# A change to a kernel

A Trainium2 kernel in raw Bass. Each change is traced through the code before it is run; then its result is given, and at the end why.

## The inputs

From the reference program:

~~~python
kernel_name = 'mk_vit_tower_d2_tok_img1024_r4_3e6fa6'
~~~

The reference program's inputs, by name, type and shape:

~~~text
x: float32 [16, 3, 112, 112]
L0_tok_W: float32 [256, 768]
L0_attn_Wq: float32 [256, 256]
L0_attn_Wk: float32 [256, 256]
L0_attn_Wv: float32 [256, 256]
L0_attn_Wb: float32 [256, 4]
L0_attn_conv_q: float32 [4, 256]
L0_attn_conv_k: float32 [4, 256]
L0_attn_conv_v: float32 [4, 256]
L0_attn_g_rms: float32 [64]
L0_attn_Wo: float32 [256, 256]
L0_attn_ln_g: float32 [256]
L0_attn_ln_b: float32 [256]
L0_ffn_wr: float32 [256, 8]
L0_ffn_br: float32 [8]
L0_ffn_w1: float32 [8, 256, 1024]
L0_ffn_b1: float32 [8, 1024]
L0_ffn_w2: float32 [8, 1024, 256]
L0_ffn_b2: float32 [8, 256]
L1_attn_norm_in_w: float32 [256]
L1_attn_conv_w: float32 [256, 1, 4]
L1_attn_conv_b: float32 [256]
L1_attn_q_w: float32 [256, 1024]
L1_attn_k_w: float32 [256, 1024]
L1_attn_v_w: float32 [256, 1024]
L1_attn_out_w: float32 [1024, 256]
L1_attn_alpha_w: float32 [256, 1024]
L1_attn_alpha_b: float32 [1024]
L1_attn_beta_w: float32 [256, 16]
L1_attn_beta_b: float32 [16]
L1_attn_head_norm_w: float32 [16, 64]
L1_attn_u1_w: float32 [256, 64]
L1_attn_u1_b: float32 [64]
L1_attn_u2_w: float32 [64, 256]
L1_attn_u2_b: float32 [256]
L1_attn_ff_norm_w: float32 [256]
L1_attn_ff_w1: float32 [256, 1024]
L1_attn_ff_w3: float32 [256, 1024]
L1_attn_ff_w2: float32 [1024, 256]
L1_ffn_w1: float32 [1024, 256]
L1_ffn_b1: float32 [1024]
L1_ffn_w2: float32 [256, 1024]
L1_ffn_b2: float32 [256]
~~~

## The kernel

This version passes the check below. Parts that the changes do not touch are left out, as marked.

~~~python
import concourse.bass as bass
from concourse import mybir
from contextlib import ExitStack
F32 = mybir.dt.float32
BF16 = mybir.dt.bfloat16
I32 = mybir.dt.int32
E4M3 = mybir.dt.float8e4
E5M10 = mybir.dt.float16
ALU = mybir.AluOpType
ACT = mybir.ActivationFunctionType
AX = mybir.AxisListType
P = 128
B, T, TP = 16, 49, 64
D, KT = 256, 2
BP, HB = B // 2, B // 2
HN = HB * T
PATCH, PK = 768, 6
E, FF, FT = 8, 1024, 8
H0, H1, DH = 4, 16, 64
TAPS = 4
LEVELS = (1, 2, 4, 8, 16, 32)
LAG = 3
# ... lines 23 to 28 stand in the diff
                  ("u1_b", 1), ("u2_b", 2), ("ff_norm", 2), ("ffn_b1", 8), ("ffn_b2", 2)):
    PAR[_name] = (_at, _n)
# ... lines 31 to 33 left out
for _name, _n in (("mean", P), ("pick", 62), ("ident", P), ("tie", E), ("eps5", 1), ("eps6", 1),
                  ("ones", P), ("upto_rows", P), ("valid", 1), ("first", 1), ("second", 1), ("pad_rows", B // 2), ("sizes", 7), ("tiles", 14)):
    CON[_name] = (_at, _n)
# ... lines 37 to 43 stand in the diff
def tower(nc, patches, tok_w, qkv0_w, wo0, small_w, moe_w1, moe_w2, moe_b1, moe_b2, rows, params, consts, masks,
          qka_w, v_w, out_w, u2_w, ff_w13, ff_w2, ffn_w1, ffn_w2, out):
    ctx = ExitStack()
    with ctx:
        def sb(name, cols, dt=F32):
            return ctx.enter_context(nc.sbuf_tensor(name, [P, cols], dt))
        def sem(name):
            return ctx.enter_context(nc.semaphore(name))
# ... lines 52 to 62 left out
        XC, SQ = WK[:, 0:2], WK[:, 2:4]
        sd = sb("sd", 2 * HN)[:, :].rearrange("p (n b t) -> p n b t", n=2, b=HB)
# ... lines 65 to 71 stand in the diff
        cmp = sb("cmp", NT * E)
        place = sb("place", 2 * BP + NT, I32)
        scatter_row, gather_row, tile_expert = place[:, 0:BP], place[:, BP:2 * BP], place[:, 2 * BP:]
        by_expert = nc.dram_tensor("by_expert", [NT * P + BP * P, D], F32, kind="Internal").ap()
# ... lines 76 to 78 left out
        def at(off, n):
            assert off + n <= AR, (off, n)
            return arena[:, off:off + n]
        PS = ctx.enter_context(nc.psum_tensor("PS", [P, 8, 512], F32))
        def bank(i, p=slice(0, P)):
            return PS[p, i, 0:HN].rearrange("p (b t) -> p b t", b=HB)
        def c(name):
            return con[:, CON[name][0]:CON[name][0] + CON[name][1]]
# ... lines 87 to 94 left out
        def over(x, k):
            return x.unsqueeze(1).broadcast_to([x.shape[0], k] + list(x.shape[1:]))
# ... lines 97 to 99 left out
        u1 = small[:, 56:184].rearrange("p (k n) -> p k n", k=2)
        br_rows, bb_rows = row[:, 0:8], row[:, 8:24]
# ... lines 102 to 108 stand in the diff
        OT0 = at(8288 + 2048, KT * B * T).rearrange("p (k b t) -> p k b t", k=KT, b=B)
        KQ = at(13280, 4 * B * TP).rearrange("p (g c b t) -> p g c b t", g=2, c=2, b=B)
        VF = at(17376, 2 * B * TP).rearrange("p (g b t) -> p g b t", g=2, b=B)
        NS0 = at(28704, BL * 4 * BL)
        U0 = at(31300, H0 * BP * T).rearrange("p (h b t) -> p h b t", h=H0, b=BP)
        W0 = at(19424, BP * D).rearrange("p (b n) -> p b n", b=BP)
# ... lines 115 to 121 stand in the diff
        YG = at(8288, BP * D).rearrange("p (b n) -> p b n", b=BP)
        NW = 4
# ... lines 124 to 129 left out
        AP1 = at(0, H1 * BP * 2 * T).rearrange("p (h b c t) -> p h b c t", h=H1, b=BP, c=2)
        A1, PT1 = AP1[:, :, :, 0], AP1[:, :, :, 1]
# ... lines 132 to 138 stand in the diff
        big = B * TP
# ... lines 140 to 145 stand in the diff
        GW = [at(S0 + 12800 + i * KT * 3 * P, KT * 3 * P).rearrange("p (k c n) -> p k c n", k=KT, c=3) for i in range(2)]
        FW13 = at(S0, KT * 2 * 1024).rearrange("p (k c n) -> p k c n", k=KT, c=2)
# ... lines 148 to 167 left out
        class Norm:
# ... lines 169 to 172 left out
            def __init__(self, src, dst, eps, center=True):
                self.src, self.dst, self.eps, self.center = src, dst, eps, center
                self.v, self.vc = Norm.count, Norm.centres
                Norm.count += 2
                Norm.centres += 2 * center
# ... lines 178 to 232 left out
            def dve(self, dve):
                self.dve_center(dve)
                self.dve_invert(dve)
                for n in range(2):
                    nc.vector.tensor_tensor(half(self.dst, n), half(XC, n), over(self.spread(dve, n), KT),
                                            ALU.mult).then_inc(self.s["done"], 1)
        def conv(dve, dst, src, name, c0, bias, s, base):
            nc.vector.tensor_scalar(dst, src[:, :, 3:52], pcol(name, c0 + 3), bias, ALU.mult,
                                    *(() if bias is None else (ALU.add,))).then_inc(s, 1)
            for i, j in enumerate((2, 1, 0)):
                dve.wait_ge(s, base + i + 1)
                nc.vector.scalar_tensor_tensor(dst, src[:, :, j:j + T], pcol(name, c0 + j), dst,
                                               ALU.mult, ALU.add).then_inc(s, 1)
# ... lines 246 to 269 stand in the diff
                            y_done=nh // 2, y_turned=nh, y_kept=nh, proj_mm=nh // 2)
            def wait(self, eng, name, value):
                eng.wait_ge(self.s[name], self.before.get(name, 0) + value)
# ... lines 273 to 302 stand in the diff
                                            ss[:, 2 * m_:2 * m_ + 2].rearrange("p b t -> p (b t)"), c("ident"))
# ... lines 304 to 311 stand in the diff
                    self.wait(pe, "rows_in", g - 3)
                for r in range(4):
                    m = nc.tensor.transpose(PS[0:self.S, g % 4, r * P:(r + 1) * P],
                                            self.Am[:, :, 1 + 4 * g + r], c("ident"))
                m.then_inc(self.s["turned_in"], 1)
            def dve_lengths(self, dve):
                S = self.S
                r = root[:, 0:2 * S].rearrange("p (k n) -> p k n", k=2)
                self.wait(dve, "rooted", 2)
                steps = [] if self.root_add is None else [
                    lambda: nc.vector.tensor_scalar(r, r, self.root_add, None, ALU.add)]
                steps += [
                    lambda: nc.vector.scalar_tensor_tensor(q_eps[:, 0:S], r[:, 0], self.eps, r[:, 0],
# ... lines 325 to 331 stand in the diff
                    step().then_inc(self.s["lengths"], 1)
            def dve_cols(self, dve, bank_):
                self.wait(dve, "cols_turned", 1)
                nc.vector.tensor_copy(
                    sys_cols[0:self.S].rearrange("p k c t -> p (k c) t"),
                    PS[0:self.S, bank_, 0:2 * P].rearrange("p (n t) -> p n t", t=TP)[:, :, 0:2 * BL]) \
                    .then_inc(self.s["lengths"], 1)
# ... lines 339 to 345 stand in the diff
                    t = 1 + 4 * g
                    k = t // BL
                    self.wait(dve, "turned_in", g + 1)
                    nc.vector.tensor_tensor(
# ... lines 350 to 361 stand in the diff
                    if i:
                        self.wait(dve, "step", 2 * i)
                    nc.vector.tensor_tensor(
                        tmp, self.NS4[:, i + 1:BL, :, i:i + 1].broadcast_to([S, n, 4, i + 1]),
                        self.TS4[:, i:i + 1, :, 0:i + 1].broadcast_to([S, n, 4, i + 1]), ALU.mult) \
                        .then_inc(self.s["step"], 1)
# ... lines 368 to 384 stand in the diff
                self.wait(act, "sums_turned", 1)
                for i in range(2):
                    nc.scalar.activation(
                        root[:, i * S:(i + 1) * S].rearrange("p (h n m) -> p n m h", h=self.nh, n=2),
                        PS[:, bank_, :].rearrange("p (m k n h) -> p k n m h", m=4, k=2, n=2)[:, i, :, :, 0:self.nh],
                        ACT.Sqrt, bias=self.root_bias).then_inc(self.s["rooted"], 1)
            def act_out(self, act):
                S = self.S
                self.wait(act, "turned_in", self.NGI)
                nc.scalar.activation(self.Am, self.Am, ACT.Copy, scale=c("first")).then_inc(self.s["a_masked"], 1)
                for g in range(self.NGO):
                    self.wait(act, "turned_out", g + 1)
                    for k, name in enumerate(("first", "second")):
                        n = min(4, (BL, T - BL)[k] - 4 * g)
# ... lines 399 to 405 stand in the diff
            def part(self, cc, n=T):
                return slice(TP * cc, TP * cc + n)
            def kept(self, eng, what, h):
                if h >= 0:
                    self.wait(eng, f"{what}_{('even', 'odd')[h % 2]}", h // 2 + 1)
            def pe_apply(self, pe):
                self.wait(pe, "u_kept", self.NU)
                self.wait(pe, "a_masked", 1)
# ... lines 414 to 531 left out
            def dve_apply(self, dve):
                for i in range(1, self.nh + 9):
                    h = i - 1
                    if h < self.nh:
                        self.wait(dve, "z_mm", h + 1)
                        if h >= 2:
# ... lines 538 to 544 stand in the diff
                    h = i - 5
# ... lines 546 to 560 left out
            def dve_scale(self, dve, j):
# ... lines 562 to 566 left out
                nc.vector.tensor_tensor(y, y, self.sums(y_var, j).unsqueeze(3).broadcast_to([P, BP, 2, DH]),
                                        ALU.mult).then_inc(self.s["y_done"], 1)
        tok_mm, tok_kept = sem("tok_mm"), sem("tok_kept")
        ln_a = Norm(H, X, "eps5")
        proj0, proj0_kept = sem("proj0"), sem("proj0_kept")
        beta0_mm, beta0_kept = sem("beta0_mm"), sem("beta0_kept")
        conv0, silu0 = sem("conv0"), sem("silu0")
# ... lines 574 to 580 stand in the diff
        aff, res0 = sem("ln_affine"), sem("residual0")
        ln_c = Norm(H, X, "eps5")
        sc_mm, sc_step, ranks_mm, x_turned, x_kept, cleared, scattered = [sem("route_" + x) for x in (
# ... lines 584 to 590 stand in the diff
        ln_d = Norm(H, X, "eps5")
        rms_in = Norm(X, None, "eps6", center=False)
# ... lines 593 to 601 stand in the diff
        rms_ff = Norm(X, None, "eps6", center=False)
        rff = sem("rms_ff_out")
        ff_mm, ff_silu, ff_g, ff_down, ff_res = [sem("ff_" + x) for x in ("mm", "silu", "gated", "down", "res")]
        ln_e = Norm(H, X, "eps5")
        wq_kept, bq_step, l_mm, l_quant, l_down, l_kept, fin = [
            sem("ffn_" + x) for x in ("wq", "bq", "mm", "quantized", "down", "kept", "fin")]
# ... lines 608 to 625 left out
        TURNED = 7 * (FT // 2 - 1) + LAG + 2
        unit = {}
        for _tau in range(N_STEPS):
            for _x in range(2):
                if at_step(_x, _tau) is not None:
                    unit[at_step(_x, _tau)] = len(unit)
# ... lines 632 to 639 stand in the diff
                moving_of[_g, _k + (_k > 0)] = len(moving_of)
# ... lines 641 to 647 left out
        piece = {(0, _u): _u for _u in range(6)}
# ... lines 649 to 652 left out
        summed = {}
# ... lines 654 to 712 left out
        def _(sp):
# ... lines 714 to 723 left out
            sp.dma_start(by_expert[0:NT * P].rearrange("(j p) n -> p j n", p=P),
                         ZR.rearrange("p (j n) -> p j n", j=NT)).then_inc(cleared, 16)
            for g in range(2):
                sp.dma_start(GW[g], qka_w[g]).then_inc(g_loaded[g % 2], 16)
            sp.wait_ge(sc_step, N_ROUTE)
            sp.wait_ge(cleared, 16)
            def load_expert(j):
                e = sp.value_load(tile_expert[0:1, j:j + 1], min_val=0, max_val=E - 1)
                for dst, src in ((MW1[j % NW], moe_w1), (MB1[j % NW], moe_b1), (MW2[j % NW], moe_w2),
# ... lines 733 to 751 stand in the diff
            for g in range(2, FT):
                sp.wait_ge(g_mm, piece[g - 2, 5] + 1)
                sp.dma_start(GW[g % 2], qka_w[g]).then_inc(g_loaded[g % 2], 16)
            sp.dma_start(OW, out_w).then_inc(loads["out_w"], 16)
            delta1.wait(sp, "out_mm", H1)
            sp.dma_start(FW13, ff_w13).then_inc(loads["ff13"], 16)
            sp.dma_start(FW2, ff_w2).then_inc(loads["ff2"], 16)
            sp.dma_start(LW1, ffn_w1).then_inc(loads["ffn1"], 16)
            sp.dma_start(LW2, ffn_w2).then_inc(loads["ffn2"], 16)
# ... lines 761 to 765 left out
            sp.wait_ge(out_stored, 64)
        @block.gpsimd
        def _(pool):
# ... lines 769 to 772 left out
                nc.gpsimd.memset(x, 0.0).then_inc(zeroed, 1)
# ... lines 774 to 780 stand in the diff
                pool.wait_ge(x_kept, b + 1)
                pool.indirect_dma_start(by_expert, bass.IndirectOffsetOnAxis(scatter_row[:, b:b + 1], 0),
                                        XTOK[:, b], None).then_inc(scattered, 16)
            for i in range(2):
                pool.wait_ge(stored[i], 16 * NT // 2)
            for b in range(BP):
                pool.indirect_dma_start(YG[:, b], None, answers,
                                        bass.IndirectOffsetOnAxis(gather_row[:, b:b + 1], 0)) \
# ... lines 789 to 805 stand in the diff
                if h == 32:
                    nc.gpsimd.tensor_tensor(K[:, :, 0:1], K[:, :, 0:1], ends[:, :, 16:17], ALU.mult).then_inc(lv_keys, 1)
# ... lines 808 to 812 left out
                    older, end = older[:, :, :, 0], end[:, :, :, 0]
# ... lines 814 to 821 stand in the diff
            pool.wait_ge(silu1, 2)
            for tau in range(N_STEPS):
# ... lines 824 to 835 stand in the diff
            for u in range(4):
                act.wait_ge(tok_mm, u + 1)
                nc.scalar.activation(half(H[:, u // 2], u % 2), bank(u), ACT.Copy).then_inc(tok_kept, 1)
            ln_a.act(act)
            act.wait_ge(zeroed, 2)
            for u in range(12):
                act.wait_ge(proj0, u + 1)
                nc.scalar.activation(CV[:, u // 2, HB * (u % 2):HB * (u % 2) + HB, 3:52], bank(4 + u % 4),
                                     ACT.Copy).then_inc(proj0_kept, 1)
# ... lines 845 to 880 left out
            def keep_piece(g, u):
                cc, n = u // 2, u % 2
                dst = (KQ_SET[g % NSET][:, 1], K_SET[g % NSET], DECAY_SET[g % NSET])[cc]
                src = bank(piece[g, u] % 3)
# ... lines 885 to 892 left out
                if cc < 2:
                    nc.scalar.activation(half(dst, n), src, ACT.Copy).then_inc(g_copied, 1)
                    nc.scalar.activation(half(WK[:, 2 * (g % 2) + cc], n), src, ACT.Square).then_inc(g_kept, 1)
                else:
                    nc.scalar.activation(half(dst, n), src, ACT.Sigmoid, bias=pcol("alpha_b", g)).then_inc(g_kept, 1)
            def keep_level(g, k):
                pb = 4 + 2 * (g % 2)
                act.wait_ge(lv_mm, unit[g, k] + 1)
                src = PS[:, pb:pb + 2, :].rearrange("p h (m s) -> p h m s", s=32)
# ... lines 902 to 908 stand in the diff
                        m = nc.scalar.activation(dst[o:o + 33, :, :, 33:T], src[o:o + 33, :, :, 16:32], ACT.Copy)
                m.then_inc(lv_act, 1)
            for u in range(6):
                keep_piece(0, u)
            for tau in range(N_STEPS):
# ... lines 914 to 922 stand in the diff
                if tau == TURNED:
                    delta1.act_roots(act, 3)
            for n in range(2):
                act.wait_ge(gate_mm, n + 1)
                nc.scalar.activation(sd[0:DH, n], bank(5 + n, slice(0, DH)), ACT.Silu,
                                     bias=pcol("u1_b", 0, slice(0, DH))).then_inc(gate_act, 1)
# ... lines 929 to 957 left out
        def _(pe):
# ... lines 959 to 1006 left out
            for u in range(4):
                g, q_ = u // 2, u % 2
# ... lines 1009 to 1047 left out
                m = nc.tensor.matmul(PS[:, 5, i * BP * E:(i + 1) * BP * E], c(name),
                                     sc[:, 3].rearrange("p b e -> p (b e)"), start=True, stop=True)
# ... lines 1050 to 1060 stand in the diff
                pe.wait_ge(xt_kept, j + 1)
                if j >= 2:
                    pe.wait_ge(gelu, FT * (j - 1))
# ... lines 1064 to 1094 left out
                    m = nc.tensor.transpose(PS[:, 4 + b % 4, k * P:(k + 1) * P], YG[:, b, k * P:(k + 1) * P], c("ident"))
# ... lines 1096 to 1115 left out
            def lengths(g):
# ... lines 1117 to 1122 left out
            def small(g, k):
                K, moving = K_SET[g % NSET], KQ_SET[g % NSET]
                pb = 4 + 2 * (g % 2)
                if k == 0:
                    pe.wait_ge(g_kept, piece[g, 3] + 1)
# ... lines 1128 to 1142 stand in the diff
                        for b in (2 * pair, 2 * pair + 1):
                            o = PS[TP * (b % 2):TP * (b % 2) + T, pb + hd]
# ... lines 1145 to 1165 left out
            for tau in range(N_STEPS):
                for x in range(2):
# ... lines 1168 to 1174 left out
                    if tau >= 7 * (FT // 2 - 1) + LAG:
                        pe.wait_ge(g_kept, len(piece))
# ... lines 1177 to 1179 left out
                    delta1.pe_sums(pe, 3)
                if tau == TURNED + 3:
# ... lines 1182 to 1190 stand in the diff
                    m = nc.tensor.matmul(bank(5 + n, slice(0, DH)), u1[:, k], half(X[:, k], n),
                                         start=(k == 0), stop=(k == KT - 1))
# ... lines 1193 to 1197 left out
            delta1.wait(pe, "rows_in", delta1.NGI)
# ... lines 1199 to 1253 left out
        def _(dve):
# ... lines 1255 to 1263 left out
                conv(dve, dst0[j][:, :, 0:T], CV[:, j], taps[j // 2], TAPS * (j % 2), None, conv0, 4 * j)
            dve.wait_ge(qk_sum, 1)
# ... lines 1266 to 1275 stand in the diff
                src = PS[:, 2 * (u % 2):2 * (u % 2) + 2, 0:8 * T].rearrange("p h (b c t) -> p h b c t", b=4, c=2)
                for cc, (dst, name) in enumerate(((A0, "strict"), (PT0, "upto"))):
# ... lines 1278 to 1331 left out
            nc.vector.tensor_tensor(beta_tok[:, :].rearrange("p (h b) -> p h b", h=H1),
                                    PS[:, 0, 0:P].rearrange("p (b h) -> p h b", h=H1),
                                    bb_rows.unsqueeze(2).broadcast_to([P, H1, BP]), ALU.add).then_inc(b1_added, 1)
            dve.wait_ge(b1_kept, 1)
            dve.wait_ge(zeroed, 10)
# ... lines 1337 to 1346 stand in the diff
                src = PS[:, pb:pb + 2, 0:HN].rearrange("p h (b t) -> p h b t", b=BP)
                mk = mask("diag").unsqueeze(1).unsqueeze(1).broadcast_to([P, 2, BP, T])
                nc.vector.copy_predicated(PT1[:, 2 * g:2 * g + 2], mk, src).then_inc(lv_kept, 1)
            def keep_level(g, k):
                pb, h = 4 + 2 * (g % 2), LEVELS[k - 1]
                dve.wait_ge(lv_mm, unit[g, k] + 1)
                src = PS[:, pb:pb + 2, :].rearrange("p h (m s) -> p (h m) s", s=32)[:, :, 0:NSLOT]
                src = src.rearrange("p m (n i) -> p m n i", i=h)
# ... lines 1355 to 1364 stand in the diff
                moving, ends = KQ_SET[g % NSET], DECAY_SET[g % NSET]
                dve.wait_ge(lv_mm, unit[g, k - 1] + 1)
                if k >= 3:
                    dve.wait_ge(lv_ends, ends_of[g, k - 1] + 1)
                if h == 32:
                    v = moving[:, :, :, 33:T]
                    nc.vector.tensor_tensor(v, v, over(ends[:, :, 32:33].broadcast_to([P, B, 16]), 2),
                                            ALU.mult).then_inc(lv_moving, 1)
# ... lines 1373 to 1375 left out
                else:
# ... lines 1377 to 1380 left out
                    m.then_inc(lv_moving, 1)
            for tau in range(N_STEPS):
                for x in range(2):
                    if at_step(x, tau) is None:
                        continue
# ... lines 1386 to 1393 stand in the diff
                if tau == TURNED - 1:
                    dve.wait_ge(g_sum, FT)
# ... lines 1396 to 1446 left out
def _constants(np):
# ... lines 1448 to 1467 left out
    def mput(name, f, toks):
        for i in range(T):
            for s, t in enumerate(toks):
                m[i, MASK[name][0] + s] = m[TP + i, MASK[name][0] + s] = f(i, t)
# ... lines 1472 to 1478 stand in the diff
def kernel(**inputs):
# ... lines 1480 to 1528 left out
~~~

## The check

Each version is built for the chip and then run in the instruction-level simulator with its race detector on. The run must end, and the outputs must be finite and agree with the reference within bounds. A version can fail by a data race, a semaphore race, a deadlock, NaN or inf, wrong values, a read of memory that it has not written, or a refusal by the build. The simulator fills memory that was never written with NaN and refuses most reads of bytes that still belong to an earlier tile. The race detector takes semaphore waits and drains, with what follows from them, as order. Queue order serves between TensorE's matmuls and transposes, except in the row-tile case below; on another engine it does not order a compute instruction's write after an earlier compute instruction's read, whatever the distance. It also counts as data races, when nothing orders them, two engines on one PSUM bank and 32-partition quadrant, reads included; two matmuls from different row tiles of one tiling mode into one bank and quadrant; and two Pool instructions in which different Q7 cores both read or both write the same 16 partitions, the cores being counted from each operand's start partition. A wait on an engine's compute instruction covers its earlier compute instructions. Most reads of SBUF or PSUM bytes last written under another tensor's name are refused, padding included.

## Change 1, to the kernel above

~~~diff
--- before.py
+++ after.py
@@ -23,6 +23,7 @@
 NT = 14
 BL = 25
 NSLOT = 24
+ROW, SYS = 136, 32
 PAR, _at = {}, 0
 for _name, _n in (("convq", 8), ("convk", 8), ("convv", 8), ("g_rms", 1), ("ln_g", 2), ("ln_b", 2),
                   ("norm_in", 2), ("conv_w", 8), ("conv_b", 2), ("alpha_b", 8), ("head_norm", 8),
@@ -37,7 +38,7 @@
     _at += _n
 NCON = _at
 MASK, _at = {}, 0
-for _name, _n in [("strict", T), ("upto", T), ("diag", T)] + [(f"level{h}", NSLOT) for h in LEVELS[:4]]:
+for _name, _n in [("strict", T), ("upto", T), ("diag", T)] + [(f"level{h}", NSLOT) for h in LEVELS[:3]]:
     MASK[_name] = (_at, _n)
     _at += _n
 NMASK = _at
@@ -65,7 +66,7 @@
         ss = sb("ss", B * TP)[:, :].rearrange("p (b t) -> p b t", b=B)
         sys_cols = sb("sys_cols", 2 * 2 * 2 * BL)[:, :].rearrange("p (k c t) -> p k c t", k=2, c=2)
         root = sb("root", 2 * P)
-        inv_k, beta_k, beta_2, q_eps, y_var = [sb(x, P) for x in ("inv_k", "beta_k", "beta_2", "q_eps", "y_var")]
+        inv_k, beta_k, beta_kk, q_eps, y_var = [sb(x, P) for x in ("inv_k", "beta_k", "beta_kk", "q_eps", "y_var")]
         beta_tok = sb("beta_tok", P)
         sc = sb("sc", 7 * BP * E)[:, :].rearrange("p (s b e) -> p s b e", s=7, b=BP)
         scm = sb("scm", 6 * BP)[:, :].rearrange("p (s b) -> p s b", s=6)
@@ -102,7 +103,7 @@
         XP = at(0, PK * B * T).rearrange("p (k n) -> p k n", k=PK)
         TW = at(4704, PK * D).rearrange("p (k n) -> p k n", k=PK)
         QW = at(6240, KT * 3 * D).rearrange("p (k n) -> p k n", k=KT)
-        TS0, TX0 = at(0, BL * 4 * BL), at(2500, BL * P)
+        TS0 = at(0, BL * ROW)
         WO0 = at(7776, KT * D).rearrange("p (k n) -> p k n", k=KT)
         CV = at(8288, 6 * B * 52).rearrange("p (j b t) -> p j b t", j=6, b=B)
         D0 = at(8288, H0 * BP * DH).rearrange("p (h b v) -> p h b v", h=H0, b=BP)
@@ -115,7 +116,7 @@
         A0 = at(21472, H0 * BP * T).rearrange("p (h b t) -> p h b t", h=H0, b=BP)
         PT0 = at(23040, H0 * BP * T).rearrange("p (h b t) -> p h b t", h=H0, b=BP)
         XTOK = at(0, BP * D).rearrange("p (b n) -> p b n", b=BP)
-        XS = at(4096, 3 * D).rearrange("p (s n) -> p s n", s=3)
+        XS = at(19648, NT * D).rearrange("p (s n) -> p s n", s=NT)
         XT = at(4864, 2 * KT * P).rearrange("p (s k n) -> p s k n", s=2, k=KT)
         G = at(5376, 2 * FT * P).rearrange("p (s f n) -> p s f n", s=2, f=FT)
         YS = at(7424, 2 * D).rearrange("p (s n) -> p s n", s=2)
@@ -132,7 +133,7 @@
         W1 = at(12544, BP * H1 * DH).rearrange("p (b n) -> p b n", b=BP)
         OT1 = at(0, FT * B * T).rearrange("p (k b t) -> p k b t", k=FT, b=B)
         S0 = 12544 + 8192
-        NS1, TS1, TX1 = at(S0, BL * 4 * BL), at(S0 + 2500, BL * 4 * BL), at(S0 + 5000, BL * P)
+        NS1, TS1 = at(S0, BL * 4 * BL), at(S0 + 2500, BL * ROW)
         U1 = at(S0 + 8200, H1 * BP * T).rearrange("p (h b t) -> p h b t", h=H1, b=BP)
         D1 = at(S0, H1 * BP * DH).rearrange("p (h b v) -> p h b v", h=H1, b=BP)
         XP1 = at(S0, KT * B * 52).rearrange("p (k b t) -> p k b t", k=KT, b=B)
@@ -140,6 +141,7 @@
         NSET, BT = 4, B * T
         K_SET = [at(S0 + 4 * BT * i, BT).rearrange("p (b t) -> p b t", b=B) for i in range(NSET)]
         KQ_SET = [at(S0 + 4 * BT * i + BT, 2 * BT).rearrange("p (c b t) -> p c b t", c=2, b=B) for i in range(NSET)]
+        FIRST_SET = [at(S0 + 4 * BT * i, 3 * BT).rearrange("p (x n) -> p x n", x=3)[:, 0:3:2] for i in range(NSET)]
         DECAY_SET = [at(S0 + 4 * BT * i + 3 * BT, BT).rearrange("p (b t) -> p b t", b=B) for i in range(NSET)]
         VW = at(S0 + 10752, KT * 1024).rearrange("p (k n) -> p k n", k=KT)
         OW = at(S0 + 8200 + 6272, FT * D).rearrange("p (f n) -> p f n", f=FT)
@@ -246,24 +248,25 @@
         class Delta:
             s = {n: sem("delta_" + n) for n in (
                 "sums_turned", "rooted", "lengths", "cols_turned", "turned_in", "a_masked", "rows_in", "unit",
-                "step", "scaled", "turned_out", "u_kept", "d1_mm", "d1_kept", "z_mm", "z_kept", "w_kept",
+                "step", "turned_out", "u_kept", "d1_mm", "d1_kept", "z_mm", "z_kept", "w_kept",
                 "delta_mm", "delta_even", "delta_odd", "out_mm", "out_even", "out_odd",
                 "squared", "y_step", "y_rooted", "y_inv", "y_done", "y_turned", "y_kept", "proj_mm")}
-            def __init__(self, before, nh, A, PT, W, U, DL, OT, NS, TS, TX, root_bias, root_add, eps, gain, OW):
+            def __init__(self, before, nh, A, PT, W, U, DL, OT, NS, TS, root_bias, root_add, eps, gain, OW):
                 self.nh, self.S = nh, nh * BP
                 self.A, self.PT, self.W, self.U, self.D, self.OT, self.OW = A, PT, W, U, DL, OT, OW
                 self.root_bias, self.root_add, self.eps, self.gain = root_bias, root_add, eps, gain
-                self.NSf, self.TSf, self.TXf = NS[0:self.S], TS[0:self.S], TX[0:self.S]
-                self.NS, self.TS = [x.rearrange("p (t c i) -> p t c i", t=BL, c=2) for x in (self.NSf, self.TSf)]
-                self.NS4, self.TS4 = [x.rearrange("p (t s j) -> p t s j", t=BL, s=4) for x in (self.NSf, self.TSf)]
-                self.TX = self.TXf.rearrange("p (t c i) -> p t c i", t=BL, c=2)
+                self.NSf, self.TSf = NS[0:self.S], TS[0:self.S]
+                self.NS = self.NSf.rearrange("p (t c i) -> p t c i", t=BL, c=2)
+                self.NS4 = self.NSf.rearrange("p (t s j) -> p t s j", t=BL, s=4)
+                self.TS4 = self.TSf.rearrange("p (t x) -> p t x", x=ROW)[:, :, 0:4 * SYS] \
+                    .rearrange("p t (s j) -> p t s j", s=4)
                 self.Am = A.rearrange("p h b t -> p (h b) t")
                 self.Um = U.rearrange("p h b t -> p (h b) t")
                 self.before = before.totals() if before else {}
             def totals(self):
                 nh = self.nh
-                return dict(sums_turned=1, rooted=2, lengths=self.n_lengths + 1, cols_turned=1, turned_in=self.NGI, a_masked=1,
-                            rows_in=self.NGI + 1, unit=9, step=2 * (BL - 1), scaled=2 * self.NGO,
+                return dict(sums_turned=1, rooted=2, lengths=self.n_lengths + 2, cols_turned=1, turned_in=self.NGI, a_masked=1,
+                            rows_in=self.NGI, unit=2, step=2 * (BL - 1),
                             turned_out=self.NGO, u_kept=self.NU, d1_mm=nh, d1_kept=nh, z_mm=nh,
                             z_kept=nh, w_kept=nh, delta_mm=nh, delta_even=nh // 2, delta_odd=nh // 2, out_mm=nh,
                             out_even=nh // 2, out_odd=nh // 2, squared=nh // 2, y_step=nh, y_rooted=nh // 2, y_inv=nh // 2,
@@ -273,30 +276,17 @@
             NGI = (T - 1) // 4
             NGO = -(-BL // 4)
             ZT = [work[:, 1024 + 512 * i:1536 + 512 * i].rearrange("p (b v) -> p b v", b=BP) for i in range(2)]
-            def pool(self, pool):
-                for x in (self.TSf, self.NS[:, BL - 1, :, BL:2 * BL], self.TX[:, :, :, 2 * BL:TP], *self.ZT):
+            def pool_clear(self, pool):
+                for x in (self.TSf, self.NS[:, BL - 1, :, BL:2 * BL]):
                     nc.gpsimd.memset(x, 0.0).then_inc(self.s["unit"], 1)
-                self.wait(pool, "unit", 5)
-                for s_ in range(4):
-                    nc.gpsimd.memset(self.TSf[:, s_ * BL::4 * BL + 1], 1.0).then_inc(self.s["unit"], 1)
-                for g in range(self.NGO):
-                    t = slice(4 * g, min(4 * g + 4, BL))
-                    n = t.stop - t.start
-                    self.wait(pool, "step", 2 * (t.stop - 1))
-                    if g == 0:
-                        self.wait(pool, "lengths", self.n_lengths + 1)
-                    for k in range(2):
-                        nc.gpsimd.tensor_tensor(
-                            self.TX[:, t, :, k * BL:(k + 1) * BL], self.TS[:, t, :, k * BL:(k + 1) * BL],
-                            sys_cols[0:self.S, 1, :, k * BL + t.start:k * BL + t.stop].rearrange("p c t -> p t c")
-                            .unsqueeze(3).broadcast_to([self.S, n, 2, BL]), ALU.mult).then_inc(self.s["scaled"], 1)
+            def pool_apply(self, pool):
                 for h in range(self.nh):
                     self.wait(pool, "z_kept", h + 1)
                     w = self.W[:, :, h * DH:(h + 1) * DH]
                     nc.gpsimd.tensor_tensor(w, w, self.ZT[h % 2], ALU.subtract).then_inc(self.s["w_kept"], 1)
             @property
             def n_lengths(self):
-                return 4 + (self.root_add is not None)
+                return 5 + (self.root_add is not None)
             def pe_sums(self, pe, bank_):
                 for m_ in range(4):
                     m = nc.tensor.transpose(PS[:, bank_, m_ * P:(m_ + 1) * P],
@@ -304,8 +294,8 @@
                 m.then_inc(self.s["sums_turned"], 1)
             def pe_cols(self, pe, bank_):
                 self.wait(pe, "lengths", self.n_lengths)
-                nc.tensor.transpose(PS[0:self.S, bank_, 0:P], beta_k[:, 0:self.S], c("ident"))
-                nc.tensor.transpose(PS[0:self.S, bank_, P:2 * P], inv_k[:, 0:self.S], c("ident")) \
+                nc.tensor.transpose(PS[0:self.S, bank_, 0:P], beta_kk[:, 0:self.S], c("ident"))
+                nc.tensor.transpose(PS[0:self.S, bank_, P:2 * P], beta_k[:, 0:self.S], c("ident")) \
                     .then_inc(self.s["cols_turned"], 1)
             def pe_rows(self, pe, g):
                 if g >= 4:
@@ -325,7 +315,8 @@
                                                            ALU.mult, ALU.mult),
                     lambda: nc.vector.reciprocal(inv_k[:, 0:S], r[:, 1]),
                     lambda: nc.vector.tensor_tensor(beta_k[:, 0:S], beta_tok[:, 0:S], inv_k[:, 0:S], ALU.mult),
-                    lambda: nc.vector.tensor_scalar(beta_2[:, 0:S], beta_k[:, 0:S], c("second"), None, ALU.mult)]
+                    lambda: nc.vector.tensor_tensor(beta_kk[:, 0:S], beta_k[:, 0:S], inv_k[:, 0:S], ALU.mult),
+                    lambda: nc.vector.tensor_scalar(inv_k[:, 0:S], inv_k[:, 0:S], c("second"), None, ALU.mult)]
                 for i, step in enumerate(steps):
                     if i:
                         self.wait(dve, "lengths", i)
@@ -339,7 +330,6 @@
             def dve_solve(self, dve):
                 S = self.S
                 self.wait(dve, "lengths", self.n_lengths + 1)
-                self.wait(dve, "unit", 9)
                 bt = sys_cols[0:S, 0].rearrange("p c t -> p t c").unsqueeze(3)
                 nj = BL - 1
                 for g in range(self.NGI):
@@ -350,12 +340,11 @@
                         self.NS[:, t - BL * k:t - BL * k + 4, :, BL * k:BL * k + nj],
                         PS[0:S, g % 4, :].rearrange("p (r c i) -> p r c i", r=4, c=2)[:, :, :, BL * k:BL * k + nj],
                         bt[:, t:t + 4].broadcast_to([S, 4, 2, nj]), ALU.mult).then_inc(self.s["rows_in"], 1)
+                self.wait(dve, "unit", 2)
+                nc.vector.tensor_copy(self.diagonal, sys_cols[0:S, 1].rearrange("p c (k j) -> p (c k) j", k=2)) \
+                    .then_inc(self.s["lengths"], 1)
                 self.wait(dve, "rows_in", self.NGI)
-                ns = self.NS4[:, 1:BL, :, 0:nj]
-                ik = sys_cols[0:S, 1].rearrange("p c (k j) -> p (c k) j", k=2)[:, :, 0:nj]
-                nc.vector.tensor_tensor(ns, ns, ik.unsqueeze(1).broadcast_to([S, BL - 1, 4, nj]),
-                                        ALU.mult).then_inc(self.s["rows_in"], 1)
-                self.wait(dve, "rows_in", self.NGI + 1)
+                self.wait(dve, "lengths", self.n_lengths + 2)
                 for i in range(BL - 1):
                     n = BL - 1 - i
                     tmp = work[0:S, 0:n * 4 * (i + 1)].rearrange("p (t s j) -> p t s j", t=n, s=4)
@@ -368,17 +357,24 @@
                     self.wait(dve, "step", 2 * i + 1)
                     rows_ = self.TS4[:, i + 1:BL, :, 0:i + 1]
                     nc.vector.tensor_tensor(rows_, rows_, tmp, ALU.subtract).then_inc(self.s["step"], 1)
+            @property
+            def diagonal(self):
+                x = self.TSf
+                return bass.AP(x.tensor, x.offset, [x.ap[0], [SYS, 4], [ROW + 1, BL]])
+            def window(self, t, k):
+                o = t * ROW + k * (SYS - BL)
+                return self.TSf[:, o:o + P]
             def pe_out(self, pe):
                 S = self.S
                 for g in range(self.NGO):
                     rows_ = min(4, BL - 4 * g)
-                    self.wait(pe, "scaled", 2 * (g + 1))
-                    if g >= 4:
-                        self.wait(pe, "u_kept", 2 * (g - 3))
-                    for r in range(rows_):
-                        m = nc.tensor.transpose(
-                            PS[:, g % 4, r * S:(r + 1) * S],
-                            self.TXf[:, (4 * g + r) * P:(4 * g + r + 1) * P], c("ident")[0:S, 0:S])
+                    self.wait(pe, "step", 2 * (4 * g + rows_ - 1))
+                    if g >= 2:
+                        self.wait(pe, "u_kept", 2 * (g - 1))
+                    for k in range(2):
+                        for r in range(rows_):
+                            m = nc.tensor.transpose(PS[:, 2 * (g % 2) + k, r * S:(r + 1) * S],
+                                                    self.window(4 * g + r, k), c("ident")[0:S, 0:S])
                     m.then_inc(self.s["turned_out"], 1)
             def act_roots(self, act, bank_):
                 S = self.S
@@ -399,7 +395,7 @@
                         if n > 0:
                             m = nc.scalar.activation(
                                 self.Um[:, :, k * BL + 4 * g:k * BL + 4 * g + n],
-                                PS[:, g % 4, 0:n * S].rearrange("p (r s) -> p s r", r=n),
+                                PS[:, 2 * (g % 2) + k, 0:n * S].rearrange("p (r s) -> p s r", r=n),
                                 ACT.Copy, scale=c(name))
                             m.then_inc(self.s["u_kept"], 1)
             NU = 2 * NGO - 1
@@ -538,7 +534,7 @@
                             self.wait(dve, "w_kept", h - 1)
                         nc.vector.tensor_tensor(
                             self.ZT[h % 2], PS[:, 2 + h % 2, :].rearrange("p (b v) -> p b v", b=BP),
-                            beta_2[:, h * BP:(h + 1) * BP].unsqueeze(2).broadcast_to([P, BP, DH]),
+                            inv_k[:, h * BP:(h + 1) * BP].unsqueeze(2).broadcast_to([P, BP, DH]),
                             ALU.mult).then_inc(self.s["z_kept"], 1)
                     if 3 <= i < self.nh + 3 and (i - 3) % 2:
                         self.keep_delta(dve, nc.vector.tensor_copy, i - 3)
@@ -574,7 +570,7 @@
         qk_sq, qk_sum, qk_done = [sem("qk0_" + x) for x in ("squared", "summed", "kept")]
         v0_turned, v0_kept = sem("v0_turned"), sem("v0_kept")
         pairs0_mm, pairs0_kept = sem("pairs0_mm"), sem("pairs0_kept")
-        delta0 = Delta(None, H0, A0, PT0, W0, U0, D0, OT0, NS0, TS0, TX0, c("eps6"), None, 1e-5,
+        delta0 = Delta(None, H0, A0, PT0, W0, U0, D0, OT0, NS0, TS0, c("eps6"), None, 1e-5,
                        lambda j: pcol("g_rms"), WO0)
         wo_kept = sem("wo_kept")
         ln_b = Norm(Y, Y, "eps5")
@@ -584,7 +580,7 @@
             "scores", "step", "ranks", "turned", "x_kept", "cleared", "scattered")]
         gathered = [sem(f"answers_gathered{i}") for i in range(BP // 2)]
         stored = [sem(f"answers_stored{i}") for i in range(2)]
-        xs_loaded = [sem(f"rows_loaded{i}") for i in range(3)]
+        xs_loaded = [sem(f"rows_loaded{i}") for i in range(NT)]
         xt_mm, xt_kept, up_mm, gelu, down_mm, y_kept, y_turned, moe_res = [
             sem("moe_" + x) for x in ("rows_turned", "rows_kept", "up", "gelu", "down", "kept",
                                       "turned", "res")]
@@ -593,9 +589,9 @@
         cvw, conv1, silu1 = sem("conv1_in"), sem("conv1"), sem("silu1")
         b1_mm, b1_added, b1_kept, v1_mm, v1_kept = sem("beta1_mm"), sem("beta1_added"), sem("beta1_kept"), sem("v1_mm"), sem("v1_kept")
         g_mm, g_copied, g_kept, g_sum, ss_kept = [sem("g_" + x) for x in ("mm", "copied", "kept", "summed", "sums_kept")]
-        lv_mm, lv_kept, lv_act, lv_moving, lv_keys, lv_ends, lv_first = [
-            sem("level_" + x) for x in ("mm", "kept", "kept_act", "moving", "keys", "ends", "first_keys")]
-        delta1 = Delta(delta0, H1, A1, PT1, W1, U1, D1, OT1, NS1, TS1, TX1, 0.0, 1e-6, 1e-6,
+        lv_mm, lv_kept, lv_act, lv_moving, lv_keys, lv_ends = [
+            sem("level_" + x) for x in ("mm", "kept", "kept_act", "moving", "keys", "ends")]
+        delta1 = Delta(delta0, H1, A1, PT1, W1, U1, D1, OT1, NS1, TS1, 0.0, 1e-6, 1e-6,
                        lambda j: pcol("head_norm", j), OW)
         gate_mm, gate_act = sem("gate_mm"), sem("gate_act")
         ow_kept = sem("ow_kept")
@@ -632,8 +628,8 @@
         order = list(unit)
         def place_of(part):
             return {gk: i for i, gk in enumerate([gk for gk in order if part(*gk)])}
-        kept_by_dve = place_of(lambda g, k: k <= 4)
-        kept_by_act = place_of(lambda g, k: k >= 5)
+        kept_by_dve = place_of(lambda g, k: k <= 3)
+        kept_by_act = place_of(lambda g, k: k >= 4)
         moving_of = {}
         for _g, _k in order:
             if _k == 0 or 1 <= _k <= 5:
@@ -733,19 +729,19 @@
                                  (MB2[j % NW], moe_b2)):
                     sp.dma_start(dst, one(src[bass.ds(e, 1)])).then_inc(w_loaded[j % NW], 16)
             def load_rows(j):
-                sp.dma_start(XS[:, j % 3], by_expert[j * P:(j + 1) * P, :]).then_inc(xs_loaded[j % 3], 16)
+                sp.dma_start(XS[:, j], by_expert[j * P:(j + 1) * P, :]).then_inc(xs_loaded[j], 16)
             load_expert(0)
             sp.wait_ge(scattered, 16 * BP)
             for j in range(3):
                 load_rows(j)
-            for j in range(1, NW):
+            load_expert(1)
+            for j in range(3, NT):
+                load_rows(j)
+            for j in range(2, NW):
                 load_expert(j)
             for j in range(NT):
                 sp.wait_ge(y_kept, j + 1)
                 sp.dma_start(answers[j * P:(j + 1) * P, :], YS[:, j % 2]).then_inc(stored[j % 2], 16)
-                if j + 3 < NT:
-                    sp.wait_ge(xt_mm, j + 1)
-                    load_rows(j + 3)
                 if j + NW < NT:
                     load_expert(j + NW)
             sp.dma_start(VW, v_w).then_inc(loads["v1"], 16)
@@ -774,7 +770,8 @@
             pool.wait_ge(proj0, 12)
             pool.wait_ge(cleared, 16)
             pool.wait_ge(qk_sum, 1)
-            delta0.pool(pool)
+            delta0.pool_clear(pool)
+            delta0.pool_apply(pool)
             pool.wait_ge(sc_step, N_ROUTE)
             pool.wait_ge(cleared, 16)
             for b in range(BP):
@@ -789,17 +786,13 @@
                     .then_inc(gathered[b // 2], 16)
             pool.wait_ge(moe_res, BP)
             nc.gpsimd.memset(at(0, H1 * BP * 2 * T), 0.0).then_inc(zeroed, 1)
-            def first_keys(g):
-                pool.wait_ge(g_kept, piece[g, 5] + 1)
-                nc.gpsimd.tensor_tensor(KQ_SET[g % NSET][:, 0], K_SET[g % NSET], DECAY_SET[g % NSET], ALU.mult) \
-                    .then_inc(lv_first, 1)
             def older_keys(g, k):
                 h = LEVELS[k - 1]
                 q = h // 2
                 K, ends = K_SET[g % NSET], DECAY_SET[g % NSET]
                 pool.wait_ge(lv_mm, unit[g, k - 1] + 1)
                 if k == 2:
-                    pool.wait_ge(lv_first, summed[g] + 1)
+                    pool.wait_ge(lv_moving, moving_of[g, 0] + 1)
                 if k >= 3:
                     pool.wait_ge(lv_ends, ends_of[g, k - 1] + 1)
                     pool.wait_ge(lv_keys, keys_of[g, k - 1] + 1)
@@ -814,8 +807,6 @@
                 else:
                     end = end.broadcast_to([P, B, n, q])
                 nc.gpsimd.tensor_tensor(older, older, end, ALU.mult).then_inc(lv_keys, 1)
-                if k == 2:
-                    pool.wait_ge(lv_moving, moving_of[g, 0] + 1)
                 pool.wait_ge(lv_keys, keys_of[g, k] + 1)
                 e0, e1 = eb[:, :, :, 0, q - 1], eb[:, :, :, 1, q - 1]
                 nc.gpsimd.tensor_tensor(e1, e1, e0, ALU.mult).then_inc(lv_ends, 1)
@@ -824,12 +815,12 @@
                 for x in range(2):
                     if at_step(x, tau) is not None:
                         g, k = at_step(x, tau)
-                        if k == 0:
-                            first_keys(g)
                         if 1 <= k <= 5:
                             older_keys(g, k + 1)
-            pool.wait_ge(lv_mm, len(order))
-            delta1.pool(pool)
+                if tau == TURNED:
+                    pool.wait_ge(lv_mm, unit[FT - NSET + 1, 6] + 1)
+                    delta1.pool_clear(pool)
+            delta1.pool_apply(pool)
         @block.scalar
         def _(act):
             act.wait_ge(loads["consts"], 96)
@@ -902,7 +893,11 @@
                 dst = AP1[:, 2 * g:2 * g + 2].rearrange("p h b c t -> p h (b c) t")
                 for cc in range(2):
                     o = TP * cc
-                    if k == 6:
+                    if k == 4:
+                        for n in range(3):
+                            m = nc.scalar.activation(dst[o:o + 9 + 16 * n, :, :, 9 + 16 * n:17 + 16 * n],
+                                                     src[o:o + 9 + 16 * n, :, :, 8 * n:8 * n + 8], ACT.Copy)
+                    elif k == 6:
                         m = nc.scalar.activation(dst[o:o + 17, :, :, 17:T], src[o:o + 17], ACT.Copy)
                     else:
                         nc.scalar.activation(dst[o:o + 1, :, :, 1:17], src[o:o + 1, :, :, 0:16], ACT.Copy)
@@ -914,9 +909,9 @@
                 for x in range(2):
                     if at_step(x, tau) is not None:
                         g, k = at_step(x, tau)
-                        if k == 6:
-                            act.wait_ge(lv_act, kept_by_act[g, 5] + 1)
                         if k >= 5:
+                            act.wait_ge(lv_act, kept_by_act[g, k - 1] + 1)
+                        if k >= 4:
                             keep_level(g, k)
                     for g, u in pieces(x, tau):
                         keep_piece(g, u)
@@ -1050,11 +1045,11 @@
             m.then_inc(ranks_mm, 1)
             pe.wait_ge(x_kept, BP)
             def turn(j):
-                pe.wait_ge(xs_loaded[j % 3], 16 * (j // 3 + 1))
+                pe.wait_ge(xs_loaded[j], 16)
                 if j >= 2:
                     pe.wait_ge(xt_kept, j - 1)
                 for k in range(KT):
-                    m = nc.tensor.transpose(PS[:, j % 2, k * P:(k + 1) * P], XS[:, j % 3, k * P:(k + 1) * P], c("ident"))
+                    m = nc.tensor.transpose(PS[:, j % 2, k * P:(k + 1) * P], XS[:, j, k * P:(k + 1) * P], c("ident"))
                 m.then_inc(xt_mm, 1)
             def up(j):
                 pe.wait_ge(w_loaded[j % NW], 64 * (j // NW + 1))
@@ -1128,15 +1123,14 @@
                     if g >= 2:
                         pe.wait_ge(lv_act, kept_by_act[g - 2, 6] + 1)
                 elif k == 1:
-                    pe.wait_ge(lv_first, summed[g] + 1)
                     pe.wait_ge(lv_moving, moving_of[g, 0] + 1)
                 else:
                     pe.wait_ge(lv_moving, moving_of[g, k] + 1)
                     pe.wait_ge(lv_keys, keys_of[g, k] + 1)
-                if 1 <= k <= 5:
+                if 1 <= k <= 4:
                     pe.wait_ge(lv_kept, kept_by_dve[g, k - 1] + 1)
-                if k == 6:
-                    pe.wait_ge(lv_act, kept_by_act[g, 5] + 1)
+                if k >= 5:
+                    pe.wait_ge(lv_act, kept_by_act[g, k - 1] + 1)
                 for pair in range(BP):
                     for hd in range(2):
                         r = slice(DH * hd, DH * hd + DH)
@@ -1182,9 +1176,10 @@
                     delta1.wait(pe, "rooted", 2)
                     delta1.pe_cols(pe, 3)
             pe.wait_ge(lv_kept, len(kept_by_dve))
-            pe.wait_ge(lv_act, len(kept_by_act))
-            delta1.wait(pe, "lengths", delta1.n_lengths + 1)
+            pe.wait_ge(lv_act, len(kept_by_act) - 1)
             for g in range(delta1.NGI):
+                if g == 4:
+                    pe.wait_ge(lv_act, len(kept_by_act))
                 delta1.pe_rows(pe, g)
             for n in range(2):
                 for k in range(KT):
@@ -1266,10 +1261,7 @@
             nc.vector.tensor_copy(ss[:, 0:HB, 0:T], bank(4)).then_inc(qk_done, 1)
             for b in range(BP):
                 dve.wait_ge(v0_turned, b + 1)
-                bt = beta_tok[:, 0:H0 * BP].rearrange("p (h b) -> p h b", h=H0)[:, :, b:b + 1]
-                nc.vector.tensor_tensor(W0[:, b].rearrange("p (h v) -> p h v", h=H0),
-                                        PS[:, b % 4, 0:D].rearrange("p (h v) -> p h v", h=H0),
-                                        bt.broadcast_to([P, H0, DH]), ALU.mult).then_inc(v0_kept, 1)
+                nc.vector.tensor_copy(W0[:, b], PS[:, b % 4, 0:D]).then_inc(v0_kept, 1)
             for u in range(4):
                 g, q_ = u // 2, u % 2
                 dve.wait_ge(pairs0_mm, u + 1)
@@ -1337,10 +1329,7 @@
             for u in range(2 * BP):
                 b, n = u // 2, u % 2
                 dve.wait_ge(v1_mm, u + 1)
-                bt = beta_tok[:, :].rearrange("p (h b) -> p h b", h=H1)[:, 8 * n:8 * n + 8, b:b + 1]
-                nc.vector.tensor_tensor(W1[:, b, n * 512:(n + 1) * 512].rearrange("p (h v) -> p h v", h=8),
-                                        PS[:, 4 + u % 4, :].rearrange("p (h v) -> p h v", h=8),
-                                        bt.broadcast_to([P, 8, DH]), ALU.mult).then_inc(v1_kept, 1)
+                nc.vector.tensor_copy(W1[:, b, n * 512:(n + 1) * 512], PS[:, 4 + u % 4, :]).then_inc(v1_kept, 1)
             def keep_diagonal(g):
                 pb = 4 + 2 * (g % 2)
                 dve.wait_ge(lv_mm, unit[g, 0] + 1)
@@ -1355,10 +1344,11 @@
                 mk = over(mask(f"level{h}").rearrange("p (n i) -> p n i", i=h), 32)
                 dst = blocks(AP1[:, 2 * g:2 * g + 2].rearrange("p h b c t -> p (h b c) t"), h)[:, :, :, 1]
                 nc.vector.copy_predicated(dst, mk, src).then_inc(lv_kept, 1)
-            def first_queries(g):
+            def first_moving(g):
                 dve.wait_ge(g_kept, piece[g, 5] + 1)
-                q_ = KQ_SET[g % NSET][:, 1]
-                nc.vector.tensor_tensor(q_, q_, DECAY_SET[g % NSET], ALU.mult).then_inc(lv_moving, 1)
+                nc.vector.tensor_tensor(KQ_SET[g % NSET].rearrange("p c b t -> p c (b t)"), FIRST_SET[g % NSET],
+                                        over(DECAY_SET[g % NSET].rearrange("p b t -> p (b t)"), 2), ALU.mult) \
+                    .then_inc(lv_moving, 1)
             def later_moving(g, k):
                 h = LEVELS[k - 1]
                 q = h // 2
@@ -1386,8 +1376,8 @@
                     g, k = at_step(x, tau)
                     if k == 0:
                         keep_diagonal(g)
-                        first_queries(g)
-                    elif k <= 4:
+                        first_moving(g)
+                    elif k <= 3:
                         keep_level(g, k)
                     if 1 <= k <= 5:
                         later_moving(g, k + 1)
@@ -1472,7 +1462,7 @@
     mput("strict", lambda i, t: i < t, range(T))
     mput("upto", lambda i, t: i <= t, range(T))
     mput("diag", lambda i, t: i == t, range(T))
-    for h in LEVELS[:4]:
+    for h in LEVELS[:3]:
         toks = [t for t in range(1, T) if (t - 1) // h % 2]
         mput(f"level{h}", lambda i, t: i > 0 and (i - 1) // (2 * h) == (t - 1) // (2 * h) and (i - 1) // h % 2 == 0, toks)
     return c, m
~~~

### Trace

**Step 1. Inventory.**
- ROW=136 and SYS=32 are added, and the mask levels drop to LEVELS[:3]. `beta_2` becomes `beta_kk`.
- TS0 and TS1 become 25·136 = 3400 columns, and TX is gone.
- XS moves to 19648 with 14 slots. FIRST_SET is added.
- Delta: semaphore `scaled` is removed, `unit` totals 2, `lengths` totals n+2, `rows_in` totals 12. The pool part splits into `pool_clear` and `pool_apply`.
- `pe_cols` turns `beta_kk` and `beta_k`. `lengths` has one more step. `dve_solve` gets a diagonal copy, and `pe_out` uses windows in banks 2(g%2)+k.
- Z is scaled by `inv_k`. W0 and W1 are plain copies.
- Level 4 moves from DVE to ACT. `lv_first` is gone and `first_moving` runs on DVE.
- `xs_loaded` has 14 semaphores. `pool_clear` for delta1 runs at TURNED. The PE tail loses its `lengths` wait and splits its `lv_act` wait.

**Step 2. Is the algebra still right?** The new system is (I + βκ²·raw)u' = βκv, with κ = inv_k. N is scaled by `beta_kk` = βκ·κ, and the right side is the diagonal `beta_k`. The second block subtracts κ·raw·u', which is `inv_k` times `second`. W is unscaled v. This is consistent.

**Step 3. Diagonal and window.** The diagonal address is 32s + 137t, at most 96 + 3288 = 3384 < 3400. Window k=1 starts at 136t+7, so system column 32 lands on partition 25 and column 96 on 89 = 64+25. The last read ends at 3264+7+128 = 3399. Padding is zeroed by `memset` of TSf. Row 24 of k=1 is not copied out (n = 24-24 = 0).

**Step 4. Is `inv_k` overwritten too early?** Each step waits `lengths` i, and the masking is the last one. PE now turns `beta_kk` and `beta_k` instead. n_lengths is 5 or 6, then the `cols` copy and the diagonal make n+2, matching totals.

**Step 5. NS and TS against the pool memsets.** DVE writes NS before waiting on `unit`. The memset touches row 24, k=1. The k=1 groups start at t=25 to 45 and fill rows 0 to 23, and row 24 is filled only in k=0 columns. These are disjoint bytes. The diagonal follows `wait(dve, "unit", 2)`.

**Step 6. `pe_out` and `act_out`.** For g=0, PE waits step 6: rows 0 to 3 are final after i=2. For g=6 it waits 48. Banks are 0,1 for even g and 2,3 for odd. g=2 waits `u_kept` 2, both copies of g=0; g=6 waits 10. Later DVE subtracts touch only later rows, and each window stays inside its 136-wide row.

**Step 7. ZT memset removed.** DVE writes all 128 partitions and 512 columns of ZT before `z_kept`. tmp needs at most 12·13·4 = 624 columns, below 1024. No gap.

**Step 8. Level 4 on ACT.** For n=0,1,2 it writes rows 0..8, 0..24, 0..40 in columns 9..16, 25..32, 41..48. The wanted rows are 1..8, 17..24, 33..40. Row 0 of columns 9..16 and rows 0..32 of 41..48 are rewritten by level 5; rows 0..16 of 25..32 by level 6. ACT waits `kept_by_act[g, k-1] + 1`. PE unit 4 waits DVE's level 3, and ACT waits unit 4, so the AP1 writes are ordered. Units 5 and 6 wait `lv_act` before reusing the bank.

**Step 9. `first_moving`.** FIRST_SET slices x=0 (K) and x=2, offset 2·BT, which is KQ[:,1]. Outputs are K·decay and Q·decay. It follows `keep_diagonal`'s wait on unit 0. Pool's first K change waits `moving_of[g,0]+1`.

**Step 10. `pool_clear` for delta1.** NS1 and TS1 span S0 to S0+5900, sets 0 and 1 (to S0+6272). Their last users are g=4 and 5. The wait is `unit[5, 6] + 1`. Pool's own ends writes reach it through DVE moving and PE. Closed.

**Step 11. XS.** Columns 19648..23232 cover W0, A0 and PT0, whose delta0 use precedes the routing. The places of the expert weights and ZR are left out. Each slot is loaded once, so `xs_loaded[j]` at 16 is exact.

**Step 12. The split `lv_act` wait.** Rows g=0..3 read tokens 1..16. The last ACT keep, (7,6), writes 17:T. g=4 reads 17..20 after the full count. Sound.

**Step 13. The removed `delta1.wait(pe, "lengths", delta1.n_lengths + 1)`.** What did it guard? `pe_cols(pe, 3)` writes bank 3, and `dve_cols` reads `PS[0:S, 3, 0:2P]`, raising `lengths` to n+1. `pe_rows` g=3 then writes `PS[0:S, 3, ...]`, and its `rows_in` wait exists only for g≥4. The g=4 wait comes after g=3.

**Step 14. Does another wait cover it?** TURNED = 21+3+2 = 26. If the two streams run seven units each with the second LAG later, (7,3) is at tau 27, (7,5) at 29 and (7,6) at 30. `pe_cols` comes at 29. The last `lv_kept` is now (7,3), which PE needs before unit (7,4), hence before `pe_cols`. So `dve_cols`, which waits for `cols_turned`, is after the last `lv_kept`. The `lv_act` waits come from ACT. The only later DVE increment that PE takes is `lv_moving` for (7,6), issued in DVE's tau 29. It covers `dve_cols` only if that is queued before it; the call stands in lines left out. Placed at the end of tau 29 or after the loop, it is covered by nothing. The Trainium skill's PSUM page says TensorE and VectorE on one bank and quadrant at once collide without arbitration, so this needs a semaphore.

**Step 15. Weighing.** The arithmetic, windows, level move and pool clearing close. The one open place is bank 3: `pe_rows` at g=3 against DVE's read in `dve_cols`, whose direct wait was removed. The likelier layout leaves it unordered, which would be reported as a data race. The unseen call position and XS neighbours leave room for a pass.

Verdict before the run: it fails with a data race (chance of passing: 42 in 100).

### Result

The version failed with a data race.

~~~text
PsumBankConflict: PSUM bank conflict (core 0): PE WRITE(PS) and the earlier DVE READ(PS) both use PSUM bank 3, partitions 0-31, and nothing orders them: the earlier instruction is DVE instruction #373 and engine PE is only synchronized with DVE instructions through #372.
Prior Instruction I-8346 : DVE TensorCopy wait:S[delta_cols_turned]>=2 out=[dt.float32@sys_cols_set:[[200, 128], [1, 200]]] in=[dt.float32@PS_set+1536:[[4096, 128], [64, 4], [1, 50]]]  update:S[delta_lengths]++1
Current Instruction I-5828 :  PE Matmult out=[dt.float32@PS_set+1536:[[4096, 128], [1, 128]]] in=[dt.float32@con_set+190:[[616, 128], [1, 128]], dt.float32@arena_set+13:[[37256, 128], [98, 128]]] start_tensor_calc=True stop_tensor_calc=True is_transpose=True tile_size=(128, 128) tile_position=(0, 0) 
~~~

## Trying a fix

Step 13 found it: DVE instruction #373 is the `dve_cols` read of bank 3 that waits `delta_cols_turned` >= 2, and I-5828 is the first transpose of `pe_rows` at g=3. PE is synchronized only through #372. It needs `lengths` at `n_lengths + 1` before g=3.

~~~diff
--- before.py
+++ after.py
@@ -1179,4 +1179,6 @@
             pe.wait_ge(lv_act, len(kept_by_act) - 1)
             for g in range(delta1.NGI):
+                if g == 3:
+                    delta1.wait(pe, "lengths", delta1.n_lengths + 1)
                 if g == 4:
                     pe.wait_ge(lv_act, len(kept_by_act))
~~~

The counted increment belongs to the `dve_cols` copy, so its read of bank 3 ends before g=3 writes there; g=0 to 2 stay free to run ahead. The copy needs only `cols_turned`, given earlier by PE, so no deadlock follows. The next `lengths` increment, the diagonal, comes after DVE's own wait for n+1, so no semaphore race arises. A second fault in the tail or in left-out lines remains possible but less likely. Chance of passing: 87 in 100.

The patched version passed the check.

The pass confirms that PE's g=3 write is ordered after DVE's read once PE waits for the copy's increment, and it shows no second fault behind the first. The patch cures the fault and keeps the rest of the change. It gives up only what PE could run past the copy from g=3 on. The check covers the simulator, as the patched version was not run on a chip. The place of the `dve_cols` call in DVE's queue stands in lines left out, so the try's claim that no deadlock follows could not be read from the printed code alone; the unchanged code waited for the same count before g=0 and passed.

## Why change 1 failed

The rule that decides the case is that accesses of two engines to one PSUM bank and 32-partition quadrant must be ordered by a semaphore wait or a drain, or by what follows from them. It stands in the check and in the Trainium skill's PSUM page. Before the change, the wait in front of the `pe_rows` loop held every group back until the copy's own increment. By that page a chip would raise `PSUM_COLLISION`, and a colliding reader mostly gets wrong data, if the two accesses meet.

The trace in hindsight. The forecast was right. Step 13 decided it, and it holds. Recounted: TURNED = 7·3 + 3 + 2 = 26, windows end at 3264 + 7 + 128 = 3399, and XS ends at 19648 + 3584 = 23232.

Step 14 rested on left-out lines, the schedule in `at_step` and the place of the `dve_cols` call, and marked both as conditions. The message settles what the second was needed for: no DVE increment that PE had taken covered the copy. Which instruction #372 is is not printed: it may be the `lv_moving` one for (7,6), or the last step of `dve_lengths`, which `pe_cols` waits for. The patched version keeps the XS placement and everything in the diff but the early release of g=3, so the doubt about the neighbours of XS in step 11 is settled for this check.

To carry over. When a semaphore wait is removed or split because its data dependency seems covered, list every PSUM bank and quadrant that the waiting engine accesses next, and check that each earlier access to them by another engine, read or write, is still ordered before it. A wait on that access's own increment or on that of a later compute instruction of the same engine gives this order, and so does a chain of such waits through other engines.
